# A change to a kernel

A Trainium2 kernel in raw Bass. Each change is traced through the code before it is run; then its result is given, and at the end why.

## The inputs

From the reference program:

~~~python
kernel_name = 'mk_flamingo_gated_d2_seqx_r4_493b93'
~~~

The reference program's inputs, by name, type and shape:

~~~text
x: float32 [4, 512, 512]
ctx_2048: float32 [4, 512, 512]
g_xattn: float32 [2]
g_ffn: float32 [2]
L0_xattn_wq: float32 [512, 512]
L0_xattn_bq: float32 [512]
L0_xattn_wkv: float32 [1024, 512]
L0_xattn_bkv: float32 [1024]
L0_xattn_wp: float32 [512, 512]
L0_xattn_bp: float32 [512]
L0_ffn_gate_w: float32 [512, 8]
L0_ffn_w1: float32 [8, 512, 448]
L0_ffn_w2: float32 [8, 448, 512]
L0_ffn_w3: float32 [8, 512, 448]
L0_ffn_sw1: float32 [512, 448]
L0_ffn_sw2: float32 [448, 512]
L0_ffn_sw3: float32 [512, 448]
L0_ffn_expert_bias: float32 [8]
L1_xattn_ln_w: float32 [512]
L1_xattn_ln_b: float32 [512]
L1_xattn_wq: float32 [2048, 512]
L1_xattn_wq_scale: float32 []
L1_xattn_q_in_scale: float32 [512]
L1_xattn_wqx: float32 [2048, 512]
L1_xattn_wqx_scale: float32 []
L1_xattn_qx_in_scale: float32 [512]
L1_xattn_wk: float32 [1024, 512]
L1_xattn_wk_scale: float32 []
L1_xattn_k_in_scale: float32 [512]
L1_xattn_wv: float32 [1024, 512]
L1_xattn_wv_scale: float32 []
L1_xattn_v_in_scale: float32 [512]
L1_xattn_w_kv_x: float32 [2048, 512]
L1_xattn_qln_w: float32 [128]
L1_xattn_qln_b: float32 [128]
L1_xattn_kln_w: float32 [128]
L1_xattn_kln_b: float32 [128]
L1_xattn_qxln_w: float32 [128]
L1_xattn_qxln_b: float32 [128]
L1_xattn_kxln_w: float32 [128]
L1_xattn_kxln_b: float32 [128]
L1_xattn_wproj: float32 [512, 4096]
L1_xattn_proj_w_scale: float32 []
L1_xattn_proj_in_scale: float32 []
L1_xattn_proj_smooth: float32 [4096]
L1_ffn_w_gate_up: float32 [2816, 512]
L1_ffn_w_down: float32 [512, 1408]
L1_ffn_norm_weight: float32 [512]
~~~

## The kernel

This version passes the check below. Parts that the changes do not touch are left out, as marked.

~~~python
import concourse.bass as bass
from concourse import mybir
from contextlib import ExitStack
F32 = mybir.dt.float32
F32R = mybir.dt.float32r
BF16 = mybir.dt.bfloat16
I32 = mybir.dt.int32
U32 = mybir.dt.uint32
U16 = mybir.dt.uint16
ALU = mybir.AluOpType
ACT = mybir.ActivationFunctionType
AX = mybir.AxisListType.X
P = 128
B, S, D = 4, 512, 512
T = B * S
NT = T // P
KT = D // P
# ... lines 18 to 20 left out
def wait(eng, sem, value):
    if not (isinstance(value, int) and value <= 0):
# ... lines 23 to 47 left out
class Links:
    def __init__(self, eng, sem, item, per_item):
        self.eng, self.sem, self.base, self.per_item, self.k = eng, sem, item * per_item, per_item, 0
# ... lines 51 to 56 left out
class Flag:
    def __init__(self, sem, per_item, depth):
        self.sem, self.per_item, self.depth = sem, per_item, depth
    def done(self, n):
        return (n + self.depth + 1) * self.per_item
    def past(self, n, k):
        assert k <= self.depth
        return (n + self.depth + 1 - k) * self.per_item
    def part(self, n, k):
        return (n + self.depth) * self.per_item + k + 1
    def free(self, n):
        return self.past(n, 2)
class Mem:
    def __init__(self, nc, tag):
        self.nc, self.tag, self.ctx, self.flags, self.sems, self.high, self.waited = (
            nc, tag, ExitStack(), [], [], [], None)
    def __enter__(self):
        return self
    def __exit__(self, *a):
        self.ctx.__exit__(*a)
        if a[0] is None and self.sems:
            self.nc.clear_and_free_semaphores(self.sems)
            self.nc.all_engine_barrier()
    def sb(self, name, shape, dt=F32):
        return self.ctx.enter_context(self.nc.sbuf_tensor(f"{self.tag}_{name}", shape, dt))
    def ps(self, name, shape, dt=F32):
        return self.ctx.enter_context(self.nc.psum_tensor(f"{self.tag}_{name}", shape, dt))
    def sem(self, name):
        self.sems.append(self.nc.alloc_semaphore(f"{self.tag}_{name}"))
        return self.sems[-1]
    def flag(self, name, per_item=1, depth=2):
        self.flags.append(Flag(self.sem(name), per_item, depth))
        return self.flags[-1]
    def store_sems(self, name):
        sems = [self.sem(f"{name}{j}") for j in range(2)]
        self.high += sems
        return sems
    def wait_apart(self, eng):
        if self.waited is None:
            self.waited = self.sem("waited")
        eng.sem_inc(self.waited, 1)
    def start_flags(self, eng):
        for f in self.flags:
            eng.sem_inc(f.sem, f.depth * f.per_item)
        for sem in self.high:
            eng.sem_inc(sem, 16)
    def block(self):
        return self.ctx.enter_context(self.nc.Block())
def constants(nc, g, t):
    with Mem(nc, "const") as m:
        s_zero, s_load, s_exp = m.sem("zero"), m.sem("load"), m.sem("expdone")
        raw = m.sb("raw", [P, 4])
        with nc.Block() as block:
# ... lines 110 to 123 left out
            @block.scalar
            def _(act):
                act.wait_ge(s_load, 32)
                nc.scalar.activation(g["tanh_gates"][:], raw[:], ACT.Tanh).then_inc(s_exp, 1)
# ... lines 128 to 134 stand in the diff
        C = m.sb("ctxT", [P, 4, KT, P])
        Chi = m.sb("ctx_hi", [P, 2, KT, S], F32R)
        Clo = m.sb("ctx_lo", [P, 2, KT, S], F32R)
        wkv_raw = m.sb("wkv_raw", [P, KT, 2 * D])
        whi = m.sb("wkv_hi", [P, KT, 2 * D], F32R)
# ... lines 140 to 148 stand in the diff
        bv = m.sb("bias_v", [P, D])
        bk = m.sb("bias_k", [P, KT])
        st = m.sb("bnstat", [P, 6])
        mv = m.sb("meanvar", [P, 2, 2])
# ... lines 153 to 158 left out
        inv = m.sb("inv", [P, 1])
        q2 = m.sb("q2", [P, D])
        hint = m.sb("hint", [P, 2, D], BF16)
        hT = m.sb("hT", [P, 2, KT, P], BF16)
# ... lines 163 to 168 stand in the diff
        Kh = m.sb("kT_hi", [P, 2, S], F32R)
        Kl = m.sb("kT_lo", [P, 2, S], F32R)
        pT = m.ps("pT", [P, KT, P], BF16)
        pQ = m.ps("pQ", [P, D])
        pK = [m.ps(f"pK{j}", [P, S]) for j in range(2)]
        pV = [m.ps(f"pV{j}", [P, D]) for j in range(2)]
        pTq = [m.ps(f"pTq{j}", [P, KT, P]) for j in range(2)]
        x_in = [m.sem(f"x_in{j}") for j in range(3)]
        c_in = [m.sem(f"c_in{j}") for j in range(4)]
        wkv_in = [m.sem(f"wkv_in{j}") for j in range(KT)]
# ... lines 179 to 185 stand in the diff
            m.sem(s) for s in ("tr", "hT", "q_mm", "qa", "q_rows", "tq", "qhi", "qlo"))
# ... lines 187 to 193 stand in the diff
        block = m.block()
        @block.sync
        def _(sp):
            def load_x(n):
# ... lines 198 to 204 left out
            def store_v(n):
                sp.wait_ge(vlo_done, n + 1)
                sp.dma_start(t["v0"][n * P:(n + 1) * P, :],
                             Vp[:, n % 2].bitcast(F32).rearrange("p h w c -> p (h w c)")).then_inc(v_stored[n % 2], 16)
            def store_k(n):
                b, j = divmod(n, BT)
                sp.wait_ge(klo_done, n + 1)
                for part, tile in ((0, Kh), (1, Kl)):
                    sp.dma_start(t["qk0"][1, part, j * P:(j + 1) * P, b * S:(b + 1) * S],
                                 tile[:, n % 2].bitcast(F32)).then_inc(k_stored[n % 2], 16)
            def store_q(n):
                b, j = divmod(n, BT)
                if j == BT - 1:
                    sp.wait_ge(qlo_done, n + 1)
                    for part, tile in ((0, Qh), (1, Ql)):
                        sp.dma_start(t["qk0"][0, part, :, b * S:(b + 1) * S].rearrange("(k p) t -> p k t", p=P),
                                     tile[:, b % 2].bitcast(F32)).then_inc(q_stored[b % 2], 16)
# ... lines 222 to 230 left out
            sp.dma_start(bk[:], t["bkv0"][0:D].rearrange("(k p) -> p k", p=P),
                         allow_slow_non_contiguous=True).then_inc(bk_in, 16)
# ... lines 233 to 236 left out
            sp.dma_start(t["sw0"][0].rearrange("(k p) -> p k", p=P), wscale[:, 0:KT],
                         allow_slow_non_contiguous=True).then_inc(sw_out, 16)
            sp.wait_ge(sw_out, 16)
            sp.dma_start(swq[:], t["sw0"][0, :].partition_broadcast(P)).then_inc(swq_in, 16)
            sp.dma_start(wraw[:, KT:], t["wp0"].rearrange("(k p) c -> p k c", p=P)).then_inc(wp_in, 16)
            for s in range(2, NT + 7):
                if s + 1 < NT:
                    load_x(s + 1)
                if s + 2 < NT:
                    load_ctx(s + 2)
                if 0 <= s - 3 < NT:
                    store_v(s - 3)
# ... lines 249 to 264 stand in the diff
                b, j = divmod(n, BT)
                pool.wait_ge(chi_done, n + 1)
                cols = slice(j * P, (j + 1) * P)
                nc.gpsimd.tensor_tensor(Clo[:, b % 2, :, cols], C[:, n % 4], Chi[:, b % 2, :, cols],
# ... lines 269 to 281 left out
            def v_lo(n):
                r = n % 2
                pool.wait_ge(vhi_done, n + 1)
                nc.gpsimd.tensor_tensor(Vp[:, r, :, 1], Vt[:, r].rearrange("p (h c) -> p h c", c=DH0),
# ... lines 286 to 294 left out
        def _(act):
            def ctx_hi(n):
                b, j = divmod(n, BT)
                act.wait_ge(c_in[n % 4], 16 * (n // 4 + 1))
                if j == 0 and b >= 2:
                    act.wait_ge(k_mm, BT * (b - 1))
                    act.wait_ge(v_mm, BT * (b - 1))
# ... lines 302 to 305 left out
            def w_copy(k):
                act.wait_ge(w_tr, k + 1)
                nc.scalar.copy(wT[k // KT][:, k % KT], pT[:].rearrange("p k t -> p (k t)")).then_inc(w_copied, 1)
# ... lines 309 to 320 left out
            def q_hi(n):
                b, j = divmod(n, BT)
                act.wait_ge(tq_done, n + 1)
                if j == 0 and b >= 2:
                    act.wait_ge(q_stored[b % 2], 32 * (b // 2))
                nc.scalar.mul(Qh[:, b % 2, :, j * P:(j + 1) * P], pTq[n % 2][:], DH0 ** -0.5).then_inc(qhi_done, 1)
            def k_hi(n):
                b, j = divmod(n, BT)
# ... lines 329 to 331 left out
                if n >= 2:
                    act.wait_ge(k_stored[n % 2], 32 * (n // 2))
                nc.scalar.activation(Kh[:, n % 2], pK[n % 2][:], ACT.Identity, bias=bk[:, j:j + 1]).then_inc(khi_done, 1)
            def v_hi(n):
                r = n % 2
                act.wait_ge(v_rows, n + 1)
                if n >= 2:
                    act.wait_ge(v_stored[r], 16 * (n // 2))
                nc.scalar.copy(Vp[:, r, :, 0], Vt[:, r].rearrange("p (h c) -> p h c", c=DH0)).then_inc(vhi_done, 1)
            for s in range(NT + 5):
# ... lines 342 to 358 left out
                if WP_AT + KT < s <= WP_AT + 2 * KT:
                    w_copy(KT + s - WP_AT - KT - 1)
        @block.vector
        def _(dve):
            v = nc.vector
            def weight_quant(o, count, links, in_sem):
                cols = slice(o, o + count)
# ... lines 366 to 369 left out
                v.tensor_scalar(wscale[:, cols], wmax[:, cols], 1.0 / INT8, 1e-8, ALU.mult, ALU.max).then_inc(w_link, 1)
                dve.wait_ge(w_link, links + 2)
                v.reciprocal(winv[:, cols], wscale[:, cols]).then_inc(w_link, 1)
# ... lines 373 to 416 left out
            def scale_q(n):
                c = n % 4
                dve.wait_ge(q_mm, n + 1)
                if n == 0:
                    dve.wait_ge(swq_in, 16)
# ... lines 422 to 429 left out
            def k_lo(n):
                j = n % BT
# ... lines 432 to 434 left out
            def q_lo(n):
                b, j = divmod(n, BT)
                cols = slice(j * P, (j + 1) * P)
                dve.wait_ge(qhi_done, n + 1)
                v.scalar_tensor_tensor(out=Ql[:, b % 2, :, cols], in0=pTq[n % 2][:], scalar=DH0 ** -0.5,
                                       in1=Qh[:, b % 2, :, cols], op0=ALU.mult, op1=ALU.subtract).then_inc(qlo_done, 1)
            for s in range(NT + 5):
# ... lines 442 to 464 left out
                if s == 1:
                    weight_quant(0, KT, 0, wq_in).then_inc(wint_done, 1)
                if WP_AT <= s < WP_AT + KT:
                    o = s - WP_AT
                    last = weight_quant(KT + o, 1, 5 * (o + 1), wp_in)
                    if o == KT - 1:
                        last.then_inc(wint_done, 1)
        @block.tensor
        def _(pe):
            def products_v(n):
                b, j = divmod(n, BT)
                tok = slice(j * P, (j + 1) * P)
# ... lines 477 to 481 left out
                for k in range(KT):
                    for x, w in ((Chi, whi), (Chi, wlo), (Clo, whi)):
                        last = nc.tensor.matmul(pV[n % 2][:], x[:, b % 2, k, tok], w[:, k, D:2 * D],
# ... lines 485 to 487 left out
            def products_k(n):
                b, j = divmod(n, BT)
                cols = slice(j * P, (j + 1) * P)
                pe.wait_ge(clo_done, BT * (b + 1))
# ... lines 492 to 499 left out
            def products_q(n):
                pe.wait_ge(hT_done, n + 1)
                if n == 0:
                    pe.wait_ge(w_copied, KT)
                if n >= 1:
                    pe.wait_ge(qa_done, n)
                for k in range(KT):
                    last = nc.tensor.matmul(pQ[:], hT[:, n % 2, k], wT[0][:, k], start=(k == 0), stop=(k == KT - 1))
                last.then_inc(q_mm, 1)
            def h_transpose(n):
# ... lines 510 to 512 left out
                if n >= WP_AT + KT:
                    pe.wait_ge(w_copied, min(2 * KT, n - WP_AT + 1))
# ... lines 515 to 524 left out
            def w_transpose(k, copies):
                pe.wait_ge(wint_done, 1 + k // KT)
                pe.wait_ge(hT_done, copies)
                if k:
                    pe.wait_ge(w_copied, k)
# ... lines 530 to 533 left out
            for s in range(NT + 4):
                if 0 <= s - 1 < NT:
                    products_v(s - 1)
                if s in (1, 2):
                    for k in (2 * s - 2, 2 * s - 1):
                        pe.wait_ge(wint_done, 1)
                        if k:
                            pe.wait_ge(w_copied, k)
# ... lines 542 to 544 left out
                if s == 2:
                    pe.wait_ge(w_copied, KT)
# ... lines 547 to 549 left out
                    products_k(s - 4)
                if 0 <= s - 2 < NT:
                    h_transpose(s - 2)
                if WP_AT + KT < s <= WP_AT + 2 * KT:
# ... lines 554 to 561 stand in the diff
    N = NG * UN
    with Mem(nc, "b") as m:
        Qs = m.sb("q_stack", [P, 2, HG0, S], F32R)
        Ks = m.sb("k_stack", [P, 2, HG0, S], F32R)
        V = m.sb("v", [P, 2, QT, 2 * P], F32R)
        Pr = m.sb("probs", [P, 4, S])
        PTh = m.sb("probsT_hi", [P, HG0, QT, S], F32R)
        PTl = m.sb("probsT_lo", [P, HG0, QT, S], F32R)
        Os = m.sb("oT", [2 * DH0, 2, S])
        osum = m.sb("o_sum", [P, 2, QT, DH0])
        O = m.sb("o", [P, 2, QT, P])
        nmax = m.sb("neg_max", [P, 4])
        rsum = m.sb("rowsum", [P, HG0, QT])
        rinv = m.sb("rowsum_inv", [P, 2, QT])
        pS = [m.ps(f"scores{j}", [P, S]) for j in range(SB)]
        pT = [m.ps(f"pT{j}", [P, QT, P]) for j in range(TB)]
# ... lines 578 to 583 stand in the diff
        s_done, nmax_done, tr_done = m.flag("scores"), m.flag("nmax"), m.flag("tr", depth=4)
        exp_done, hi_done, lo_done, o_mm = m.flag("exp", depth=6), m.flag("hi"), m.flag("lo", depth=6), m.flag("o_mm", depth=16)
        oT_done, oTr_done, o_done = m.flag("oT"), m.flag("oTr"), m.flag("o_done", depth=4)
        QK_LOADS = 8
# ... lines 588 to 590 left out
        block = m.block()
        def where(i, r):
            n = i * 2 + r
            return n // (H0 // HG0) * S, n % (H0 // HG0) * P
# ... lines 595 to 609 stand in the diff
            def store(i, r):
                n = i * 2 + r
                tok, ch = where(i, r)
                sp.wait_ge(o_done.sem, o_done.depth + (n + 1) * HG0)
                sp.dma_start(t["o0"][bass.ds(tok, S), bass.ds(ch, P)].rearrange("(k p) c -> p k c", p=P),
                             O[:, r]).then_inc(o_out[r], 16)
# ... lines 616 to 621 stand in the diff
        def _(pool):
            nc.gpsimd.memset(Z[:], 0.0).then_inc(zeroed, 1)
# ... lines 624 to 630 stand in the diff
        def _(pe):
# ... lines 632 to 638 stand in the diff
                                 stop=True).then_inc(s_done.sem, 1)
            def transposes(i, r):
                n = i * 2 * UN + r
                pe.wait_ge(exp_done.sem, exp_done.done(n))
                pe.wait_ge(lo_done.sem, lo_done.past(n, reuse(r, TB, 2 * UN)))
# ... lines 644 to 646 left out
            def values(i, r):
                n, nh = i * 2 * UN + r, i * 2 * HG0 + r // QT
                gb, h, k = place(r)
# ... lines 650 to 652 left out
                if r % UN == 0:
                    pe.wait_ge(v_in[gb], i * 16 + 16)
                vT = V[:, gb, k, bass.ts(h, 2 * DH0)]
# ... lines 656 to 658 left out
            def o_transposes(i, r):
                nh = i * 2 * HG0 + r // QT
                gb, h, q = place(r)
# ... lines 662 to 666 left out
                for k in range(QT):
                    last = nc.tensor.transpose(pR[:, k], Os[:, h % 2, bass.ts(k, P)],
                                               g["ident"][0:2 * DH0, 0:2 * DH0])
# ... lines 670 to 672 left out
        def _(act):
            def exps(i, r):
                n, nh = i * 2 * UN + r, i * 2 * HG0 + r // QT
                gb, h, q = place(r)
# ... lines 677 to 682 left out
            def high(i, r):
                n = i * 2 * UN + r
                gb, h, q = place(r)
                act.wait_ge(tr_done.sem, tr_done.done(n))
                if q == 0:
                    wait(act, o_mm.sem, o_mm.past(n - (HG0 - 1) * QT, 1))
                nc.scalar.copy(PTh[:, h, :, bass.ts(q, P)], pT[r % TB][:]).then_inc(hi_done.sem, 1)
            def o_copy(i, r):
                n, nh = i * 2 * UN + r, i * 2 * HG0 + r // QT
                gb, h, q = place(r)
# ... lines 693 to 699 left out
        def _(dve):
            def maxima(i, r):
                n = i * 2 * UN + r
                dve.wait_ge(s_done.sem, s_done.done(n))
# ... lines 704 to 706 left out
            def low(i, r):
                n = i * 2 * UN + r
                gb, h, q = place(r)
# ... lines 710 to 712 left out
            def normalise(i, r):
                nh = i * 2 * HG0 + r // QT
                gb, h, q = place(r)
# ... lines 716 to 723 left out
                if h == 0:
                    dve.wait_ge(o_out[gb], 16 + i * 16)
                nc.vector.tensor_tensor(O[:, gb, :, h * DH0:(h + 1) * DH0], osum[:, h % 2],
                                        rinv[:, h % 2].unsqueeze(2).to_broadcast([P, QT, DH0]),
# ... lines 728 to 736 left out
def l0_output(nc, g, t):
# ... lines 738 to 749 left out
    with Mem(nc, "c") as m:
        wpT = m.sb("wpT", [P, KT, D], BF16)
# ... lines 752 to 793 left out
        before = m.sb("before", [P, NT, E0, E0])
# ... lines 795 to 812 left out
        slot = m.sb("slot", [P, NT, E0])
# ... lines 814 to 854 left out
        def _(sp):
# ... lines 856 to 872 left out
            sp.dma_start(swp[:], t["sw0"][1, :].partition_broadcast(P)).then_inc(c_in, 16)
            sp.dma_start(bp[:], t["bp0"].partition_broadcast(P)).then_inc(c_in, 16)
            load(0)
            sp.dma_start(wpT[:], t["wp0T"].rearrange("(k p) c -> p k c", p=P)).then_inc(c_in, 16)
# ... lines 877 to 899 left out
        def _(pool):
# ... lines 901 to 905 left out
            def rstd_of(n):
                c = slice(n, n + 1)
# ... lines 908 to 1008 left out
        def _(dve):
# ... lines 1010 to 1015 left out
            def quant(n):
                c = slice(n % 4, n % 4 + 1)
# ... lines 1018 to 1029 left out
            def residual(n):
                c = slice(n % 4, n % 4 + 1)
# ... lines 1032 to 1097 left out
            def places():
# ... lines 1099 to 1119 left out
                link(v.tensor_tensor(slot[:], pre[:], base[:, 0:NT], ALU.add))
                link(v.tensor_tensor(paired[:], slot[:], wide(limit[:]), ALU.is_lt))
                link(v.tensor_tensor(paired[:], paired[:], wide(ps[:]), ALU.mult))
                link(v.tensor_tensor(slot[:], slot[:], wide(ss[:]), ALU.add))
                link(v.tensor_tensor(slot[:], slot[:], paired[:], ALU.add))
                for c in range(TOPK):
                    v.tensor_tensor(sel[:, c], pick[:, c], slot[:], ALU.mult)
# ... lines 1127 to 1189 left out
        def _(pe):
# ... lines 1191 to 1198 left out
            def project(n):
# ... lines 1200 to 1202 left out
                for k in range(KT):
                    last = nc.tensor.matmul(pY[:], oT[:, n % 2, k], wpT[:, k], start=(k == 0), stop=(k == KT - 1))
# ... lines 1205 to 1524 left out
Q_, K_, V_, SLOTS = 0, 2 * BR1, 3 * BR1, 4 * BR1
OPERANDS = (K_, Q_, Q_ + 1, K_ + 1, Q_ + 2, Q_ + 3, V_, V_ + 1)
# ... lines 1527 to 1538 left out
def combine_norm(nc, g, t, carry):
# ... lines 1540 to 1545 left out
    CHUNKS_AT = (0, 0, 0, 1, 1, 1, 1, 1, 1, 1, 2, 1, 2, 1, 2, 1)
# ... lines 1547 to 1550 left out
    def chunks_at(r):
        if not 0 <= r < NT:
            return ()
        first = sum(CHUNKS_AT[:r])
        return range(first, first + CHUNKS_AT[r])
    with Mem(nc, "f") as m:
# ... lines 1557 to 1603 left out
        v_stored, k_stored, xq_stored = carry.vx_stored, carry.kx_stored, carry.xq_stored
# ... lines 1605 to 1611 left out
        wT = t["w_qkv"].rearrange("(k p) c -> p k c", p=P)
        xq = t["xq"].rearrange("v (k p) t -> k p v t", p=P)
        @block.sync
        def _(sp):
            def load_w(q):
# ... lines 1617 to 1622 left out
                sp.dma_start(Wr[:, q % 4], wT[:, k, cg * CG:(cg + 1) * CG]).then_inc(w_in[q % 4], 16)
# ... lines 1624 to 1634 left out
            def store_v(r, h):
                sp.wait_ge(v_copied, 2 * r + h + 1)
                sp.dma_start(t["v1"][1, r * P:(r + 1) * P, h * CG:(h + 1) * CG], Vo[:, h]).then_inc(v_stored[h], 16)
            def store_k(r, h):
                sp.wait_ge(ko_done, 2 * r + h + 1)
                at = (GROUPS[2 + h] - 2) * CG
                sp.dma_start(t["lnT"][at:at + CG, r * P:(r + 1) * P].rearrange("(h p) t -> p h t", p=P),
                             Ko[:, h]).then_inc(k_stored[h], 16)
# ... lines 1643 to 1649 left out
            sp.dma_start(lnw[:], t["ln_w"].rearrange("(k p) -> p k", p=P), allow_slow_non_contiguous=True).then_inc(c_in, 16)
            sp.dma_start(lnb[:], t["ln_b"].rearrange("(k p) -> p k", p=P), allow_slow_non_contiguous=True).then_inc(c_in, 16)
            sp.dma_start(ins[:], t["in_scales"].rearrange("v (k p) -> p v k", p=P), allow_slow_non_contiguous=True).then_inc(c_in, 16)
            sp.dma_start(klw[:], t["head_ln_w"][3:4, :].rearrange("v p -> p v"), allow_slow_non_contiguous=True).then_inc(kl_in, 16)
            sp.dma_start(klb[:], t["head_ln_b"][3:4, :].rearrange("v p -> p v"), allow_slow_non_contiguous=True).then_inc(kl_in, 16)
# ... lines 1655 to 1658 left out
            for r in range(NT + 2):
# ... lines 1660 to 1679 left out
                if r == 3:
                    sp.wait_ge(w_centred, 2 * KT)
                    sp.dma_start(Wr[:], wT[:, :, 0:CG]).then_inc(carry.w_in, 16)
# ... lines 1683 to 1740 left out
        def _(act):
            def w_high(q):
                if q < 2 * KT:
                    act.wait_ge(w_in[q % 4], 16 * (q // 4 + 1))
                    src = Wr[:, q % 4]
                else:
                    act.wait_ge(w_centred, q - 2 * KT + 1)
                    src = W2[:, q % 2]
                nc.scalar.copy(Wh[:, q // KT, q % KT], src).then_inc(w_hi, 1)
# ... lines 1750 to 1760 left out
            def v_copy(r, h):
                i = 2 * r + h
                act.wait_ge(v_mm, i + 1)
                if r >= 1:
                    act.wait_ge(v_stored[h], 16 * r)
                nc.scalar.copy(Vo[:, h], pV[h][:]).then_inc(v_copied, 1)
            def affine(r, h):
                i = 2 * r + h
                act.wait_ge(kt_done, i + 1)
                if r >= 1:
                    act.wait_ge(k_stored[h], 16 * r)
# ... lines 1772 to 1976 left out
def l1_projections(nc, g, t, carry):
# ... lines 1978 to 1982 left out
    with Mem(nc, "g") as m:
# ... lines 1984 to 2004 left out
        stored, v_stored = m.store_sems("stored"), m.store_sems("v_stored")
# ... lines 2006 to 2016 left out
        def _(sp):
            m.start_flags(sp)
            carry.start_flags(sp)
            def w_load(cg):
                sp.wait_ge(w_scaled.sem, w_scaled.past(cg, 1))
                sp.dma_start(Wr[:], t["w_qkv"].rearrange("(k p) c -> p k c", p=P)[:, :, bass.ds(cg * CG, CG)]).then_inc(w_in, 16)
# ... lines 2023 to 2041 left out
            def store_v(seg, i, r):
                if seg not in NORM:
                    n = item(seg, i, r)
                    sp.wait_ge(vc.sem, vc.done(n))
                    sp.dma_start(t["v1"][0, bass.ts(r, P), bass.ds((i - FIRST_CG[seg]) * CG, CG)],
                                 Vo[:, r % 2]).then_inc(v_stored[r % 2], 16)
            def next_operands(seg, i, r):
                if last(i) and r in (3, 5):
                    if r == 3:
                        for h in range(2):
                            sp.wait_ge(stored[h], 16 + 16 * sum(COUNTS[k] for k in NORM) // 2)
                            sp.wait_ge(v_stored[h], 16 + 16 * NT // 2)
                    load_group(sp, t, carry, (r - 3) // 2, (r - 3) // 2)
            segments(sp, COUNTS, NT, [(store, 6), (store_v, 2), (loads, 0), (next_operands, 0)], straight_end=NT)
            for r in range(2):
                sp.wait_ge(stored[r], 16 + 16 * sum(COUNTS[k] for k in NORM) // 2)
                sp.wait_ge(v_stored[r], 16 + 16 * COUNTS[3] // 2)
        @block.tensor
        def _(pe):
            def products(seg, i, r):
                n = item(seg, i, r)
                first = isinstance(i, int) and i == 0
# ... lines 2064 to 2094 left out
        def _(act):
            def scale(cg, k):
                act.wait_ge(w_in, cg * 16 + 16)
                act.wait_ge(w_centred.sem, w_centred.part(cg, k - 2))
                nc.scalar.activation(W1[:, k % 2], Wr[:, k], ACT.Identity,
                                     scale=fac[:, k, bass.ds(cg, 1)]).then_inc(w_scaled.sem, 1)
            def hi(cg, k):
                act.wait_ge(w_centred.sem, w_centred.part(cg, k))
                wait(act, mm.sem, (cg - 1) * NT + mm.depth)
# ... lines 2104 to 2112 left out
            def squares(seg, i, r):
# ... lines 2114 to 2118 left out
                else:
                    act.wait_ge(v_stored[r % 2], 16 + n // 2 * 16)
# ... lines 2121 to 2130 left out
            def next_hi(seg, i, r):
                if last(i) and r >= NT // 2:
                    k = r - NT // 2
                    slot = OPERANDS[k]
                    act.wait_ge(carry.raw_in[0], LOADS * 16)
                    nc.scalar.copy(carry.hi[0][:, slot], carry.raw[:, 0, slot]).then_inc(carry.op_hi.sem, 1)
# ... lines 2137 to 2179 left out
        def _(pool):
# ... lines 2181 to 2200 left out
            def next_lo(seg, i, r):
                if last(i) and r >= NT // 2:
                    k = r - NT // 2
                    slot = OPERANDS[k]
# ... lines 2205 to 2210 left out
def l1_attention(nc, g, t, carry):
    QT = S // P
    BR = 2
    UN = BR * HPG * QT
# ... lines 2215 to 2218 left out
    with Mem(nc, "h") as m:
# ... lines 2220 to 2238 left out
        s_done, nmax_done, exp_done, rinv_done, norm_done, tr_done, hi_done, lo_done, o_mm = (
# ... lines 2240 to 2248 left out
        def split_of(i, r):
            j, odd = divmod(r % UN, 2)
            gb = r // UN
# ... lines 2252 to 2256 left out
        def _(sp):
            m.start_flags(sp)
            sp.dma_start(smooth[:], t["smooth"].rearrange("(k p) -> p k", p=P), allow_slow_non_contiguous=True).then_inc(c_in, 16)
# ... lines 2260 to 2264 left out
            def store(i, r):
                gb, br, h, q = place(r)
                if q != QT - 1:
                    return
                nh, n = i * 2 * HU + r // QT, i * 2 + gb
                sp.wait_ge(o_done.sem, o_done.done(nh))
                row = ((n % G1) * HPG + br * H1 + h) * DH1
                sp.dma_start(t["cat"][bass.ds(row, P), bass.ds(n // G1 * S, S)], Out[:, nh % 2 if isinstance(nh, int) else h]
# ... lines 2273 to 2277 left out
        def _(pe):
            def scores(i, r):
                n = i * 2 * UN + r
                gb, br, h, q = place(r)
                if r % UN == 0:
                    pe.wait_ge(op_lo.sem, op_lo.part(i * 2 + gb, 5))
                pe.wait_ge(exp_done.sem, exp_done.free(n))
                lhs, rhs, tok = Q_ + br * HPG + h, K_ + br, bass.ts(q, P)
                nc.tensor.matmul(pS[r % 2][:], Hi[gb][:, lhs, tok], Hi[gb][:, rhs], start=True, stop=False)
                nc.tensor.matmul(pS[r % 2][:], Hi[gb][:, lhs, tok], Lo[:, gb, rhs], start=False, stop=False)
                nc.tensor.matmul(pS[r % 2][:], Lo[:, gb, lhs, tok], Hi[gb][:, rhs], start=False,
                                 stop=True).then_inc(s_done.sem, 1)
# ... lines 2290 to 2296 left out
            def values(i, r):
                n, nh = i * 2 * UN + r, i * 2 * HU + r // QT
                gb, br, h, k = place(r)
                if r % UN == 0:
                    pe.wait_ge(op_lo.sem, op_lo.done(i * 2 + gb))
# ... lines 2302 to 2304 left out
                vh, vl = Hi[gb][:, V_ + br, bass.ts(k, P)], Lo[:, gb, V_ + br, bass.ts(k, P)]
# ... lines 2306 to 2309 left out
        def buffers_free(eng, n, k):
            if k == 0:
                wait(eng, s_done.sem, s_done.depth + (n - 1) * UN)
            if k == 6:
                wait(eng, o_mm.sem, o_mm.depth + (n - 1) * UN)
        @block.scalar
        def _(act):
            def operand_hi(n, gb, slot, k):
                wait(act, raw_in[gb], ((n - gb) // 2 + 1) * LOADS * 16)
                buffers_free(act, n, k)
                nc.scalar.copy(Hi[gb][:, slot], Raw[:, gb, slot]).then_inc(op_hi.sem, 1)
# ... lines 2321 to 2330 left out
            def high(i, r):
                n = i * 2 * UN + r
                gb, br, h, q = place(r)
# ... lines 2334 to 2337 left out
            def o_scale(i, r):
                n, nh = i * 2 * UN + r, i * 2 * HU + r // QT
                gb, br, h, q = place(r)
                if q != QT - 1:
                    return
                if isinstance(n, int) and n < QT:
# ... lines 2344 to 2346 left out
                nc.scalar.activation(Yb[:, h], pO[h][:], ACT.Identity,
                                     scale=sminv[:, bass.ds((i * 2 + gb) % G1 * HPG + (br * H1 + h), 1)]).then_inc(o_scaled.sem, 1)
            pipeline(act, N, 2 * UN, [(high, 5), (exps, 1), (operands, 0), (o_scale, 10)])
        @block.vector
        def _(dve):
# ... lines 2352 to 2356 left out
            def maxima(i, r):
                n = i * 2 * UN + r
                dve.wait_ge(s_done.sem, s_done.done(n))
# ... lines 2360 to 2367 left out
            def low(i, r):
                n = i * 2 * UN + r
                gb, br, h, q = place(r)
# ... lines 2371 to 2373 left out
            def head_end(fn):
                def at(i, r):
                    gb, br, h, q = place(r)
# ... lines 2377 to 2405 left out
        def _(pool):
            def operand_lo(n, gb, slot, k):
                pool.wait_ge(op_hi.sem, op_hi.part(n, k))
                buffers_free(pool, n, k)
                nc.gpsimd.tensor_tensor(Lo[:, gb, slot], Raw[:, gb, slot], Hi[gb][:, slot],
# ... lines 2411 to 2426 left out
def l1_output_and_ffn(nc, g, t):
    with Mem(nc, "k") as m:
        X3 = m.sb("x3", [P, NT, D])
        MV = m.sb("meanvar", [P, NT, 2])
        with Mem(nc, "k1") as m1:
            l1_output(nc, g, t, m1, X3, MV)
        with Mem(nc, "k2") as m2:
            l1_ffn(nc, g, t, m2, X3, MV)
def l1_output(nc, g, t, m, X3, MV):
# ... lines 2436 to 2460 left out
    s_in, s_done, x_in = m.sem("s_in"), m.sem("s_done"), m.sem("x_in")
# ... lines 2462 to 2468 left out
    def _(sp):
# ... lines 2470 to 2472 left out
        def load(seg, i, r):
# ... lines 2474 to 2476 left out
            sp.dma_start(Cb[:, r], t["cat"][bass.ds(k * P, P), seg * HT * P:(seg + 1) * HT * P]).then_inc(c_in[r], 16)
            if seg == 0:
                sp.wait_ge(w_lo.sem, w_lo.past(n, 4))
                sp.dma_start(Wr[:, r], t["wprojT"][bass.ds(k * P, P), :]).then_inc(w_in[r], 16)
            if isinstance(n, int) and n == CK * 3 // 4:
                sp.dma_start(X3[:], t["x2"].rearrange("(n p) d -> p n d", p=P)).then_inc(x_in, 16)
        segments(sp, [CK, CK], U, [(load, 0)], straight_end=CK // 2)
# ... lines 2484 to 2492 left out
    def _(pe):
        def products(half, i, r, first=False, last=False):
# ... lines 2495 to 2498 left out
            k = bass.ds(n - half * CK, 1)
            for j in range(HT):
                if first and half == 1:
                    pe.wait_ge(x3_done.sem, x3_done.done(j))
                lhsT = Ct[:, r % 2, bass.ts(j, P)]
                nc.tensor.matmul(pA[j][:], lhsT, Wh[:, k].rearrange("p a d -> p (a d)"), start=first, stop=False)
# ... lines 2505 to 2508 left out
        for half in range(2):
            base = half * CK // U
            for r in range(U):
                products(half, base, r, first=(r == 0))
# ... lines 2513 to 2518 left out
    def _(dve):
        v = nc.vector
        def high(i, r):
            n = i * U + r
            dve.wait_ge(w_in[r], i * 16 + 16)
            v.tensor_copy(Wh[:, bass.ds(n, 1)].rearrange("p a d -> p (a d)"), Wr[:, r]).then_inc(w_hi.sem, 1)
        dve.wait_ge(s_in, 32)
        v.tensor_tensor(gs[:, 0:1], sc[:, 0:1], sc[:, 1:2], ALU.mult).then_inc(s_done, 1)
        dve.wait_ge(s_done, 1)
        v.tensor_tensor(gs[:, 1:2], gs[:, 0:1], g["tanh_gates"][:, 1:2], ALU.mult).then_inc(s_done, 1)
# ... lines 2529 to 2538 left out
        dve.wait_ge(s_done, 2)
# ... lines 2540 to 2577 left out
    def _(pool):
        def low(i, r):
            n = i * U + r
            k = bass.ds(n, 1)
# ... lines 2582 to 2598 left out
        for part in range(NP + 1):
# ... lines 2600 to 2608 left out
def l1_ffn(nc, g, t, m, X3, MV):
# ... lines 2610 to 2663 left out
    def _(sp):
# ... lines 2665 to 2669 left out
        def store(n, b):
            sp.wait_ge(x4d.sem, x4d.done(n))
            sp.dma_start(t["out"][bass.ds(n * P, P), :], X4[:, b]).then_inc(stored[b], 16)
# ... lines 2673 to 2713 left out
    def _(act):
        def hT_copy(n, b):
            act.wait_ge(tr1.sem, tr1.done(n))
            act.wait_ge(gu.sem, gu.depth + (n - 1) * CH if not isinstance(n, int) or n >= 1 else gu.depth)
# ... lines 2718 to 2731 left out
        def centre(n, b):
            act.wait_ge(xb.sem, xb.free(n))
            nc.scalar.activation(Xa[:, b], X3[:, bass.ds(n, 1)].rearrange("p a d -> p (a d)"), ACT.Identity,
                                 bias=sbias[:, 1, bass.ds(n, 1)], scale=srow[:, bass.ds(n, 1)]).then_inc(xa.sem, 1)
# ... lines 2736 to 2738 left out
    def _(dve):
        v = nc.vector
        def scale(n, b):
            c = slice(b, b + 1)
# ... lines 2743 to 2762 left out
        def hidden_scale(n, b):
            c = slice(b, b + 1)
            dve.wait_ge(hd.sem, hd.depth + (n + 1) * CH)
# ... lines 2766 to 2782 left out
        def residual(n, b):
# ... lines 2784 to 2786 left out
            v.scalar_tensor_tensor(out=X4[:, b], in0=pD[:], scalar=fo[:, b:b + 1],
                                   in1=X3[:, bass.ds(n, 1)].rearrange("p a d -> p (a d)"),
# ... lines 2789 to 2794 left out
    def _(pool):
# ... lines 2796 to 2825 left out
        for k, step in enumerate(steps):
# ... lines 2827 to 2830 left out
class Carry:
    def __init__(self, m):
        self.w_raw = m.sb("w_raw", [P, KT, 512])
        self.w_in = m.sem("w_in")
        self.vx_stored, self.kx_stored, self.xq_stored = (
            [m.sem(f"{s}{j}") for j in range(2)] for s in ("vx_stored", "kx_stored", "xq_stored"))
        self.hi_second = m.sb("hi_second", [P, SLOTS, S], F32R)
        self.x_in = [m.sem(f"x_in{j}") for j in range(NT)]
        self.hi = [None, self.hi_second]
        self.m = m
# ... lines 2841 to 2847 left out
    def start_flags(self, eng):
        for f in (self.op_hi, self.op_lo):
            eng.sem_inc(f.sem, f.depth * f.per_item)
def load_group(sp, t, carry, n, rb):
    QT = S // P
    tok, gr = n // G1 * S, n % G1
    for br in range(BR1):
        for base, slot, heads in ((br * H1, Q_ + br * HPG, HPG), (BR1 * H1 + br * G1, K_ + br, 1)):
            row = (gr * heads + base) * DH1
            sp.dma_start(carry.raw[:, rb, slot:slot + heads], t["lnT"][bass.ds(row, heads * DH1), bass.ds(tok, S)]
                         .rearrange("(h p) t -> p h t", p=P)).then_inc(carry.raw_in[rb], 16)
        sp.dma_start(carry.raw[:, rb, V_ + br].rearrange("p (k c) -> p k c", k=QT),
                     t["v1"][br, bass.ds(tok, S), bass.ds(gr * DH1, DH1)]
                     .rearrange("(k p) c -> p k c", p=P)).then_inc(carry.raw_in[rb], 16)
def combine_project_attend(nc, g, t):
    with Mem(nc, "n") as m:
# ... lines 2864 to 2868 left out
def load_kind_constants(sp, g, t, k_in):
    for tile, name, pattern in ((g["kind_scales"], "in_scales", "v (k p) -> p v k"), (g["head_ln_w"], "head_ln_w", "v p -> p v"),
                                (g["head_ln_b"], "head_ln_b", "v p -> p v")):
        sp.dma_start(tile[:], t[name].rearrange(pattern, p=P), allow_slow_non_contiguous=True).then_inc(k_in, 16)
# ... lines 2873 to 2885 left out
    dve.wait_ge(k_done, 8)
def load_x(sp, t, carry, dst, kind, r):
    if kind == 0:
        for h in range(2):
# ... lines 2890 to 2895 stand in the diff
        "ident16": nc.alloc_sbuf_tensor("ident16", [P, P], BF16),
        "neg_half": nc.alloc_sbuf_tensor("neg_half", [P, 16], F32),
        "tanh_gates": nc.alloc_sbuf_tensor("tanh_gates", [P, 4], F32),
        "w_mean": nc.alloc_sbuf_tensor("w_mean", [P, 2], F32),
# ... lines 2900 to 2906 left out
def flamingo(nc, t, out):
    scratch = dict(
        v0=([T, 2 * D], F32),
        qk0=([2, 2, D, T], F32),
        sw0=([2, D], F32), wp0T=([D, D], BF16),
# ... lines 2912 to 2916 left out
        v1=([2, T, G1 * DH1], F32), cat=([2 * H1 * DH1, T], BF16),
        wguq=([D, 2 * F1], BF16), wdq=([F1, D], BF16), abs_totals=([P, 2], F32))
    for name, (shape, dt) in scratch.items():
        t[name] = nc.dram_tensor(name, shape, dt).ap()
# ... lines 2921 to 2928 stand in the diff
    l1_output_and_ffn(nc, g, t)
def layouts(np, a):
    def at(name):
        return np.asarray(a[name])
# ... lines 2933 to 2938 left out
    return dict(
# ... lines 2940 to 2947 left out
        in_scales=np.stack([l1(k + "_in_scale") for k in kinds]),
        w_scales=np.stack([l1("w" + k + "_scale").reshape(()) for k in kinds]),
        head_ln_w=np.stack([l1(k + "ln_w") for k in ("q", "qx", "k", "kx")]),
        head_ln_b=np.stack([l1(k + "ln_b") for k in ("q", "qx", "k", "kx")]),
# ... lines 2952 to 2955 left out
def kernel(**inputs):
# ... lines 2957 to 2968 left out
    return r.results[0]["out_x"].reshape(B, S, D)
~~~

## The check

Each version is built for the chip and then run in the instruction-level simulator with its race detector on. The run must end, and the outputs must be finite and agree with the reference within bounds. A version can fail by a data race, a semaphore race, a deadlock, NaN or inf, wrong values, a read of memory that it has not written, or a refusal by the build. The simulator fills memory that was never written with NaN and refuses most reads of bytes that still belong to an earlier tile.

## Change 1, to the kernel above

~~~diff
--- before.py
+++ after.py
@@ -128,7 +128,7 @@
                 act.wait_ge(s_exp, 1)
 H0, DH0 = 16, 32
 HG0 = P // DH0
-def l0_projections(nc, g, t):
+def l0_projections(nc, g, t, written):
     BT = S // P
     with Mem(nc, "a") as m:
         X = m.sb("x", [P, 3, D])
@@ -140,9 +140,7 @@
         wlo = m.sb("wkv_lo", [P, KT, 2 * D], F32R)
         wraw = m.sb("wq_wp", [P, 2 * KT, D])
         wint = m.sb("wint", [P, 2 * KT, D], BF16)
-        wT = [m.sb("wqT", [P, KT, D], BF16), m.sb("wpT", [P, KT, D], BF16)]
         wmax = m.sb("wmax", [P, 2 * KT])
-        wscale = m.sb("wscale", [P, 2 * KT])
         winv = m.sb("winv", [P, 2 * KT])
         swq = m.sb("swq", [P, D])
         bq = m.sb("bias_q", [P, D])
@@ -163,6 +161,8 @@
         qa = m.sb("qa", [P, D])
         Qt = m.sb("q_rows", [P, 2, D])
         Vt = m.sb("v_rows", [P, 2, D])
+        wT = [m.sb("wqT", [P, KT, D], BF16), m.sb("wpT", [P, KT, D], BF16)]
+        wscale = m.sb("wscale", [P, 2 * KT])
         Vp = m.sb("v_parts", [P, 2, H0, 2, DH0], F32R)
         Qh = m.sb("qT_hi", [P, 2, KT, S], F32R)
         Ql = m.sb("qT_lo", [P, 2, KT, S], F32R)
@@ -179,7 +179,7 @@
         wq_in, wp_in, bk_in, bq_in, bv_in = (m.sem(s) for s in ("wq_in", "wp_in", "bk_in", "bq_in", "bv_in"))
         w_link, wint_done, w_tr, w_copied = m.sem("w_link"), m.sem("wint_done"), m.sem("w_tr"), m.sem("w_copied")
         whi_done, wlo_done = m.sem("whi"), m.sem("wlo")
-        sw_out, swq_in, w_out = m.sem("sw_out"), m.sem("swq_in"), m.sem("w_out")
+        sw_out, swq_in, w_out = m.sem("sw_out"), m.sem("swq_in"), written.w
         mv_done, rstd_done, hn_done, int_done = m.sem("mv"), m.sem("rstd"), m.sem("hn"), m.sem("int")
         st_link, q_link, pool_link = m.sem("st_link"), m.sem("q_link"), m.sem("pool_link")
         tr_done, hT_done, q_mm, qa_done, q_rows, tq_done, qhi_done, qlo_done = (
@@ -187,7 +187,7 @@
         v_mm, v_rows, vhi_done, vlo_done = (m.sem(s) for s in ("v_mm", "v_rows", "vhi", "vlo"))
         k_mm, khi_done, klo_done = (m.sem(s) for s in ("k_mm", "khi", "klo"))
         chi_done, clo_done = m.sem("chi"), m.sem("clo")
-        q_stored, k_stored, v_stored = ([m.sem(f"{s}_stored{j}") for j in range(2)] for s in "qkv")
+        q_stored, k_stored, v_stored = written.q, written.k, written.v
         ctxT = t["ctxT"].rearrange("(k p) t -> p k t", p=P)
         wkvT = t["wkv0T"].rearrange("(k p) c -> p k c", p=P)
         WP_AT = 6
@@ -249,16 +249,12 @@
                 if 0 <= s - 6 < NT:
                     store_k(s - 6)
                     store_q(s - 6)
-            sp.wait_ge(wint_done, 2)
-            sp.dma_start(t["sw0"][1].rearrange("(k p) -> p k", p=P), wscale[:, KT:],
-                         allow_slow_non_contiguous=True).then_inc(w_out, 16)
-            sp.wait_ge(w_copied, 2 * KT)
-            sp.dma_start(t["wp0T"].rearrange("(k p) c -> p k c", p=P), wT[1][:]).then_inc(w_out, 16)
-            sp.wait_ge(w_out, 32)
-            for r in range(2):
-                sp.wait_ge(v_stored[r], 16 * NT // 2)
-                sp.wait_ge(k_stored[r], 32 * NT // 2)
-                sp.wait_ge(q_stored[r], 32 * B // 2)
+                if s == WP_AT + 2 * KT + 2:
+                    sp.wait_ge(wint_done, 2)
+                    sp.dma_start(t["sw0"][1].rearrange("(k p) -> p k", p=P), wscale[:, KT:],
+                                 allow_slow_non_contiguous=True).then_inc(w_out, 16)
+                    sp.wait_ge(w_copied, 2 * KT)
+                    sp.dma_start(t["wp0T"].rearrange("(k p) c -> p k c", p=P), wT[1][:]).then_inc(w_out, 16)
         @block.gpsimd
         def _(pool):
             def ctx_lo(n):
@@ -554,8 +550,8 @@
                     w_transpose(KT + s - WP_AT - KT - 1, s - 1)
                 if 0 <= s - 4 < NT:
                     q_transpose(s - 4)
-def l0_attention(nc, g, t):
-    QT = S // P
+def l0_attention(nc, g, t, written):
+    QT = BT = S // P
     UN = HG0 * QT
     NG = B * H0 // HG0
     SB, TB = 3, 3
@@ -578,6 +574,7 @@
         pO = m.ps("pO", [2 * DH0, S])
         pR = m.ps("pR", [P, QT, 2 * DH0])
         qk_in = [m.sem("qk_in0"), m.sem("qk_in1")]
+        qk_first = m.sem("qk_first")
         v_in = [m.sem("v_in0"), m.sem("v_in1")]
         o_out = m.store_sems("o_out")
         dve_link = m.sem("dve_link")
@@ -595,15 +592,35 @@
         @block.sync
         def _(sp):
             m.start_flags(sp)
+            def load_stacks(n, r, heads, landed):
+                tok, ch = n // (H0 // HG0) * S, n % (H0 // HG0) * P
+                for w, stack, parts in ((0, Qs, (0, 0, 1, 1)), (1, Ks, (0, 1, 0, 1))):
+                    for slot, part in enumerate(parts):
+                        src = t["qk0"][w, part, bass.ds(ch, P), bass.ds(tok, S)].rearrange("(h p) t -> p h t", p=DH0)
+                        sp.dma_start(stack[slot * DH0:(slot + 1) * DH0, r, heads].bitcast(F32),
+                                     src[:, heads]).then_inc(landed, 16)
+            def inputs_written(n):
+                if n == 0:
+                    sp.wait_ge(written.q[0], 32)
+                for j in range(2):
+                    if n == 0:
+                        sp.wait_ge(written.k[j], 32 * BT // 2)
+                        sp.wait_ge(written.v[j], 16 * BT // 2)
+                    if n == 1:
+                        sp.wait_ge(written.q[j], 32 * B // 2)
+                        sp.wait_ge(written.k[j], 32 * NT // 2)
+                        sp.wait_ge(written.v[j], 16 * NT // 2)
             def load(i, r):
                 n = i * 2 + r
                 tok, ch = where(i, r)
                 wait(sp, s_done.sem, s_done.depth + (n - 1) * UN)
-                for w, stack, parts in ((0, Qs, (0, 0, 1, 1)), (1, Ks, (0, 1, 0, 1))):
-                    for slot, part in enumerate(parts):
-                        src = t["qk0"][w, part, bass.ds(ch, P), bass.ds(tok, S)]
-                        sp.dma_start(stack[slot * DH0:(slot + 1) * DH0, r].bitcast(F32),
-                                     src.rearrange("(h p) t -> p h t", p=DH0)).then_inc(qk_in[r], 16)
+                if isinstance(n, int) and n < 2:
+                    inputs_written(n)
+                if isinstance(n, int) and n == 0:
+                    load_stacks(n, r, slice(0, 1), qk_first)
+                    load_stacks(n, r, slice(1, HG0), qk_in[r])
+                else:
+                    load_stacks(n, r, slice(0, HG0), qk_in[r])
                 wait(sp, o_mm.sem, o_mm.depth + (n - 1) * UN)
                 sp.dma_start(V[:, r].bitcast(F32), t["v0"][bass.ds(tok, S), bass.ds(ch * 2, 2 * P)]
                              .rearrange("(k p) c -> p k c", p=P)).then_inc(v_in[r], 16)
@@ -616,6 +633,7 @@
             pipeline(sp, NG, 2, [(load, 0), (store, 2)])
             for r in range(2):
                 sp.wait_ge(o_out[r], 16 + 16 * NG // 2)
+            sp.wait_ge(written.w, 32)
         def place(r):
             return r // UN, r % UN // QT, r % QT
         @block.gpsimd
@@ -624,7 +642,7 @@
             pool.wait_ge(zeroed, 1)
             rows = t["rows"].rearrange("n d -> (n d)")
             for k in range(NG):
-                pool.wait_ge(s_done.sem, s_done.depth + k * UN)
+                pool.wait_ge(s_done.sem, s_done.depth + max(k * UN, UN // 2))
                 pool.dma_start(rows[k * ZR * D:(k + 1) * ZR * D].rearrange("(p a) -> p a", p=P), Z[:]).then_inc(z_out, 16)
             pool.wait_ge(z_out, 16 * NG)
         @block.tensor
@@ -632,7 +650,10 @@
             def scores(i, r):
                 n = i * 2 * UN + r
                 gb, h, q = place(r)
-                if r % UN == 0:
+                first = isinstance(i, int) and i == 0 and gb == 0
+                if r == 0 and first:
+                    pe.wait_ge(qk_first, QK_LOADS * 16)
+                if r == (QT if first else gb * UN):
                     pe.wait_ge(qk_in[gb], i * QK_LOADS * 16 + QK_LOADS * 16)
                 pe.wait_ge(exp_done.sem, exp_done.past(n, reuse(r, SB, 2 * UN)))
                 nc.tensor.matmul(pS[r % SB][:], Qs[:, gb, h, bass.ts(q, P)], Ks[:, gb, h], start=True,
@@ -2890,6 +2911,15 @@
             sp.wait_ge(carry.xq_stored[h], 16 * 2 * (r // (S // P) + 1))
     sp.dma_start(dst.rearrange("p (k c) -> p k c", k=KT).bitcast(F32),
                  t["xq"][kind].rearrange("(k p) t -> p k t", p=P)[:, :, bass.ts(r, P)]).then_inc(carry.x_in[r], 16)
+class FirstOperands:
+    def __init__(self, m):
+        self.q, self.k, self.v = ([m.sem(f"{s}_stored{j}") for j in range(2)] for s in "qkv")
+        self.w = m.sem("w_out")
+def project_attend(nc, g, t):
+    with Mem(nc, "ab") as m:
+        written = FirstOperands(m)
+        l0_projections(nc, g, t, written)
+        l0_attention(nc, g, t, written)
 def globals_(nc):
     return {
         "ident": nc.alloc_sbuf_tensor("ident", [P, P], F32),
@@ -2921,8 +2951,7 @@
     t["out"] = out
     g = globals_(nc)
     constants(nc, g, t)
-    l0_projections(nc, g, t)
-    l0_attention(nc, g, t)
+    project_attend(nc, g, t)
     l0_output(nc, g, t)
     l0_experts(nc, g, t)
     combine_project_attend(nc, g, t)
~~~

### Trace

1. The hunks, in order.
- `l0_projections` gains `written`.
- `wT` and `wscale` move from between `wint` and `winv` to just after `Vt`, before `Vp`. Shapes do not change.
- `w_out` becomes `written.w`. `q_stored`, `k_stored` and `v_stored` become `written.q`, `written.k` and `written.v`.
- The sync tail loses its final waits. The stores of `wscale[:, KT:]` and `wT[1]` move into the loop at `s == WP_AT + 2 * KT + 2`.
- `l0_attention` gains `written`, `BT` and `qk_first`.
- `load` is split into `load_stacks` and `inputs_written`, and group 0 loads head 0 apart from heads 1 to 3.
- `sp.wait_ge(written.w, 32)` is added at the end of the sync stream.
- The pool zeroing threshold becomes `max(k * UN, UN // 2)`.
- `scores` waits on `qk_first` at r = 0 and on `qk_in[0]` at r = 4 for the first group.
- `FirstOperands` and `project_attend` hold the seven semaphores in an outer `Mem` "ab".

2. Stores of Mem "a" can now be in flight when its SBUF is released. Their sources are `wscale`, `wT[1]`, `Vp`, `Qh`, `Ql`, `Kh` and `Kl`. Does a buffer of Mem "b" land on them? Both contexts start at the same stack height, since "ab" allocates only semaphores.
Bytes per partition in "a" up to the moved `wT`: X 6144, C 8192, Chi and Clo 32768, wkv_raw, whi, wlo and wraw 65536, wint 8192, wmax and winv 64, swq, bq and bv 6144, bk, st and mv 56, inv 4, q2, hint, hT and qa 8192, Qt and Vt 8192. The sum is 143484, plus whatever lines 153 to 158 add. Every live source lies at or above that height.

3. Bytes in "b": Qs and Ks 32768, V 8192, Pr 8192, PTh and PTl 65536, Os 4096, osum 1024, O 4096, and nmax, rsum and rinv 112. The sum is 124016. `Z` is not printed; it holds ZR*D/128 elements, or 16*ZR bytes if fp32. It would need ZR above 1216 to reach 143484, meaning over 19000 rows in `rows` for 2048 tokens. ZR is left out, so this is not fully closed, but the gap is at least 19468 bytes. In the old order `wT` would have begun near 120832, inside "b", so the move is what keeps the stores clear of `PTl` through `O`. The total size of "a" does not change.

4. Does anything of "a" below 143484 have an outstanding DMA? The visible loads into X, C, the weights and the biases have semaphores for their consumers, such as `c_in`, `wp_in` and `swq_in`. The first scale store is waited by `sp.wait_ge(sw_out, 16)`. The Mem exit then runs `all_engine_barrier`, ordering compute accesses of "a" before those of "b".

5. Semaphore clearing. The exit of "a" clears only `m.sems` of "a". The seven written semaphores belong to "ab", so late increments do not meet a clear there. The exit of "ab" comes after group 1 waits `written.q` at 32*4/2 = 64, `written.k` at 32*16/2 = 256 and `written.v` at 16*16/2 = 128, plus `written.w` at 32. These are all the increments: q has two batches per parity times two DMAs, k has eight items times 32, v has eight items times 16. The barrier of "b" stands between those waits and the clear.

6. Can the partial waits of group 0 be met by the wrong increments? `written.q[0] >= 32`: batch 0 gives 32 and batch 2 gives the next 32. `q_hi(8)` waits `q_stored[0] >= 32` before it writes `Qh`, and the batch 2 store waits `qlo_done`, so its increments follow batch 0's full landing.
`written.k[j] >= 64`: items 0 and 2, or 1 and 3, give 64. `k_hi(n)` waits `32 * (n // 2)`, so item 4 cannot be stored before items 0 and 2 have landed. `written.v[j] >= 32` follows likewise from `v_hi`. The Trainium skill's DMA page warns that two DMAs sharing one semaphore can fill each other's count. Here each threshold is the full total of every DMA issued until it is reached.

7. Does group 0 read only what those waits cover? Its tokens are 0 to 511 and its channels 0 to 127. The q store of batch 0 covers all channels for columns 0 to 511, k item 0 covers rows 0 to 127, and v items 0 to 3 cover rows 0 to 511 of `v0`. Stores still in flight write other rows or columns. Group 1 waits for everything, and later groups follow on the same sequencer.

8. The guard `isinstance(n, int) and n < 2` needs the first trip peeled. `pipeline` is left out. Its entry `(store, 2)` with unroll 2 needs a first trip without stores, and `wait` and other stages test for int values, which fits an unrolled first trip. The same applies to `first` in `scores`. The printed lines do not contradict it.

9. `scores` in the first group: r = 0 waits `qk_first >= 128`, from eight DMAs (two stacks times four slots) on `slice(0, 1)`. Rows r = 0 to 3 use h = 0. At r = 4, where h becomes 1, `qk_in[0] >= 128` is waited, from the eight DMAs on `slice(1, HG0)`. At r = 16, gb = 1, `qk_in[1] >= 128`. In trip i = 1, r = 0 waits 256 on `qk_in[0]`: 128 from group 0 and 128 from group 2. Group 2's load waits `s_done` at depth + 16, after all sixteen score groups of group 0 and so after both semaphores were consumed. No counts mix.

10. Operands of `load_stacks`: source [32, 1, 512], [32, 3, 512] or [32, 4, 512], against `stack[32 partitions, r, heads]` of the same shape. Partitions come from dim 0. The rows are contiguous fp32 and no cast is made, since the F32R tile is bitcast to F32. The formula for `tok` and `ch` equals that of `where`.

11. The moved stores in "a": the sync loop covers s = 2 to 22, so s = 16 runs once. All x and context loads are issued by s = 14. Can `w_copied >= 8` deadlock? The last `w_copy` is in ScalarE step 14. By sync step 16, v items up to 13, k items up to 10 and q batches 0 and 1 are stored. ScalarE step 14 needs k or v stores two items behind its own, which lie below these. `wint_done >= 2` comes from VectorE step 9. No cycle forms. Both stores increment `written.w`, and only the full 32 is waited.

12. The DRAM readers of `sw0[1]` and `wp0T` are in `l0_output`, after `sp.wait_ge(written.w, 32)` and the barrier of "b". The SBUF of "c" may cover `wT[1]`, but only after that wait.

13. The pool threshold for k = 0 is depth + 8. Eight scores complete without needing the zeroing, so nothing is held for ever. For k ≥ 1 it is unchanged.

14. No fault was found. The riskiest new access is the overlap of late "a" stores with "b" buffers. The move of `wT` and `wscale` after `Vt` closes it, given a modest `Z`, together with `inputs_written` for the DRAM side. The unseen `pipeline` and ZR leave a small remainder. The forecast is a pass.

Verdict before the run: it passes the check (chance of passing: 88 in 100).

### Result

The version passed the check. It also gave the right result on a Trainium2 chip.

## Why change 1 passed

A near version failed with a semaphore race:

~~~text
SemaphoreRace: PE (I-2324) waits for semaphore $107 b_qk_in0 >= 128, which can be met by SP (I-2080) (incremented it to 16), SP (I-2081) (incremented it to 32), SP (I-2082) (incremented it to 48), SP (I-2083) (incremented it to 64), SP (I-2084) (incremented it to 80), SP (I-2085) (incremented it to 96), SP (I-2086) (incremented it to 112), SP (I-2087) (incremented it to 128) and also by SP (I-2088) (incremented it to 144), SP (I-2089) (incremented it to 160), SP (I-2090) (incremented it to 176), SP (I-2091) (incremented it to 192), SP (I-2092) (incremented it to 208), SP (I-2093) (incremented it to 224), SP (I-2094) (incremented it to 240), SP (I-2095) (incremented it to 256): on hardware th [cut]
~~~

From that version to this one:

~~~diff
--- before.py
+++ after.py
@@ -575,4 +575,5 @@
         pR = m.ps("pR", [P, QT, 2 * DH0])
         qk_in = [m.sem("qk_in0"), m.sem("qk_in1")]
+        qk_first = m.sem("qk_first")
         v_in = [m.sem("v_in0"), m.sem("v_in1")]
         o_out = m.store_sems("o_out")
@@ -592,5 +593,5 @@
         def _(sp):
             m.start_flags(sp)
-            def load_stacks(n, r, heads):
+            def load_stacks(n, r, heads, landed):
                 tok, ch = n // (H0 // HG0) * S, n % (H0 // HG0) * P
                 for w, stack, parts in ((0, Qs, (0, 0, 1, 1)), (1, Ks, (0, 1, 0, 1))):
@@ -598,5 +599,5 @@
                         src = t["qk0"][w, part, bass.ds(ch, P), bass.ds(tok, S)].rearrange("(h p) t -> p h t", p=DH0)
                         sp.dma_start(stack[slot * DH0:(slot + 1) * DH0, r, heads].bitcast(F32),
-                                     src[:, heads]).then_inc(qk_in[r], 16)
+                                     src[:, heads]).then_inc(landed, 16)
             def inputs_written(n):
                 if n == 0:
@@ -617,8 +618,8 @@
                     inputs_written(n)
                 if isinstance(n, int) and n == 0:
-                    load_stacks(n, r, slice(0, 1))
-                    load_stacks(n, r, slice(1, HG0))
+                    load_stacks(n, r, slice(0, 1), qk_first)
+                    load_stacks(n, r, slice(1, HG0), qk_in[r])
                 else:
-                    load_stacks(n, r, slice(0, HG0))
+                    load_stacks(n, r, slice(0, HG0), qk_in[r])
                 wait(sp, o_mm.sem, o_mm.depth + (n - 1) * UN)
                 sp.dma_start(V[:, r].bitcast(F32), t["v0"][bass.ds(tok, S), bass.ds(ch * 2, 2 * P)]
@@ -650,9 +651,9 @@
                 n = i * 2 * UN + r
                 gb, h, q = place(r)
-                first = isinstance(i, int) and i == 0
-                if r % UN == 0:
-                    pe.wait_ge(qk_in[gb], (i + 1) * QK_LOADS * 16 + (0 if gb or first else QK_LOADS * 16))
-                if r == QT and first:
-                    pe.wait_ge(qk_in[0], 2 * QK_LOADS * 16)
+                first = isinstance(i, int) and i == 0 and gb == 0
+                if r == 0 and first:
+                    pe.wait_ge(qk_first, QK_LOADS * 16)
+                if r == (QT if first else gb * UN):
+                    pe.wait_ge(qk_in[gb], i * QK_LOADS * 16 + QK_LOADS * 16)
                 pe.wait_ge(exp_done.sem, exp_done.past(n, reuse(r, SB, 2 * UN)))
                 nc.tensor.matmul(pS[r % SB][:], Qs[:, gb, h, bass.ts(q, P)], Ks[:, gb, h], start=True,
~~~

The likeliest place to break is the split load of group 0. `load` issues eight DMAs for head 0, then eight for the other heads, with no wait between the batches. DMA completion is not ordered by issue (the Trainium skill, DMA page), so a shared semaphore cannot show which batch has landed.

The near version put both batches on `qk_in[r]`. The message shows PE waiting for `b_qk_in0 >= 128`, which can be met by SP I-2080 to I-2087 and also by I-2088 to I-2095. The eight increments of 16 that PE meant are indistinguishable from eight others, so the first matmul could read head 0 before it landed.

Here `load_stacks(n, r, slice(0, 1), qk_first)` separates them. `pe.wait_ge(qk_first, QK_LOADS * 16)` needs 128, the full total of that semaphore. At r = QT = 4, where h becomes 1, `qk_in[0]` needs 128, again everything issued on it so far. Group 2 adds to `qk_in[0]` only after `wait(sp, s_done.sem, s_done.depth + (n - 1) * UN)`, that is depth + 16, so after all of group 0's scores and PE's wait. At i = 1 the threshold is 256, the sum of both.

The trace in hindsight. The forecast was right. Step 9 decided it: the two batches count on different semaphores, 128 each, and group 2 starts only after sixteen scores. It did not compare this with one shared semaphore.

Step 3 is false in saying that the move "is what keeps the stores clear of `PTl` through `O`". `PTl` ends at 114688 bytes and the printed tiles of "b" sum to 124016. In the old order `wqT` began at 120832, but the stored `wT[1]` began at 124928 and `wscale` at 129056, both above them. Only the unprinted `Z` could reach them. Step 14 repeats this reason.

Step 3 (`Z`), step 8 (`pipeline`) and step 11 (ScalarE order) rested on left-out lines; the passing run leaves no failure there.

To carry over. When one load is split so that a consumer can start on its first part, check that each DMA batch in flight has its own semaphore, or that every increment a wait does not count is ordered after that wait or after the increments it counts.
